# A change to a kernel

A Trainium2 kernel in raw Bass. Each change is traced through the code before it is run; then its result is given, and at the end why.

## The inputs

From the reference program:

~~~python
kernel_name = 'mk_flamingo_gated_d2_seqx_r8_7bd7d8'
~~~

The reference program's inputs, by name, type and shape:

~~~text
x: float32 [4, 256, 256]
ctx_2048: float32 [4, 256, 256]
g_xattn: float32 [2]
g_ffn: float32 [2]
L0_ffn_gate_w: float32 [256, 8]
L0_ffn_w1: float32 [8, 256, 128]
L0_ffn_b1: float32 [8, 128]
L0_ffn_w2: float32 [8, 128, 256]
L0_ffn_b2: float32 [8, 256]
L0_ffn_shared_w1: float32 [256, 256]
L0_ffn_shared_b1: float32 [256]
L0_ffn_shared_w2: float32 [256, 256]
L0_ffn_shared_b2: float32 [256]
L1_ffn_rw1: float32 [256, 128]
L1_ffn_rw2: float32 [128, 8]
L1_ffn_w1: float32 [8, 256, 1024]
L1_ffn_b1: float32 [8, 1024]
L1_ffn_w2: float32 [8, 1024, 256]
L1_ffn_b2: float32 [8, 256]
~~~

## The kernel

This version passes the check below. Parts that the changes do not touch are left out, as marked.

~~~python
from contextlib import ExitStack
import numpy as np
import concourse.bass as bass
from concourse import mybir
F32 = mybir.dt.float32
BF16 = mybir.dt.bfloat16
F16 = mybir.dt.float16
I32 = mybir.dt.int32
U32 = mybir.dt.uint32
ALU = mybir.AluOpType
ACT = mybir.ActivationFunctionType
AX = mybir.AxisListType
P = 128
# ... lines 14 to 17 left out
X_SCALE = 256.0
W_SCALE = 64.0
G_SCALE = 16.0
# ... lines 21 to 25 left out
    def __init__(self, sem, step=1):
        self.sem, self.step, self.n = sem, step, 0
# ... lines 28 to 31 left out
def flamingo(nc, x, ctx, ctx_t, gates2, gate_w, w1a, b1a, w2a, b2a, rw1, rw2, w1d, b1d, w2d, b2d, out):
    N, D = x.shape
    T = N // P
    KC = D // P
    E = gate_w.shape[2]
    B = 4
    S = N // B
    HT = T // 2
    CA = w1a.shape[1]
    with ExitStack() as stack:
        def sb(name, shape, dt):
            return stack.enter_context(nc.sbuf_tensor(name, shape, dt))
        def sem(name):
            return stack.enter_context(nc.semaphore(name))
        HEADS = 16
        DH = D // HEADS
        ROWS = len(Q_PART) * DH
        HID = w1d.shape[3]
        HC8 = HID // P
        PAIRS = 2 * N
        TILES = PAIRS // P + E - 1
# ... lines 53 to 55 left out
        ROW = D + E
        token_rows = nc.dram_tensor("token_rows", [N, ROW], U32).ap()
        k_parts = nc.dram_tensor("k_parts", [3, D, N], BF16).ap()
        W1_ = sb("W1", [P, 64 * 256], F32)
        arena = sb("arena", [P, 113 * 256], F32)
        def at(kb, shape, dt):
            size = 1
            for n in shape:
                size *= n
            words = size * mybir.dt.size(dt) // 4
            o = int(kb * 256)
            v = arena[:, o:o + words].bitcast(dt) if dt != F32 else arena[:, o:o + words]
            if len(shape) == 1:
                return v
            names = "abcd"[:len(shape)]
            return v.rearrange(f"p ({' '.join(names)}) -> p {' '.join(names)}",
                               **{c: n for c, n in zip(names, shape)})
        X = sb("X", [P, T, D], F32)
# ... lines 74 to 78 left out
        tg = sb("tg", [P, 4], F32)
# ... lines 80 to 86 left out
        KS = W1_[:, 48 * 256:60 * 256].bitcast(BF16).rearrange("p (s k n) -> p s k n", s=3, k=KC)
        KR = W1_[:, 40 * 256:48 * 256].rearrange("p (k n) -> p k n", k=KC)
# ... lines 89 to 100 left out
        after = sb("after", [P, P], F32)
        ones = sb("ones", [P, P], F32)
# ... lines 103 to 111 left out
        WM = sb("WM", [P, 2, 2, HEADS], F32)
# ... lines 113 to 118 left out
        STG = sb("STG", [P, 2, HID], F32)
# ... lines 120 to 123 left out
        RHL = at(92, [2, N], F16)
        GROUPS, LANE = 4, 32
        GB16 = at(96, [HC8, E, LANE], F16)
# ... lines 127 to 129 left out
        XR = at(106, [2, ROW], U32)
        W1S = [at(72, [2, KC, HID], F16), at(80, [2, KC, HID], F16),
               STG[:, :, :].rearrange("p i n -> p (i n)").bitcast(F16)
               .rearrange("p (s k n) -> p s k n", s=2, k=KC)]
        XRH = XR.rearrange("p q w -> p (q w)").bitcast(F16).rearrange("p (q w) -> p q w", q=2)[:, :, 0:2 * D]
        XRG = XR.rearrange("p q w -> p (q w)").bitcast(F32).rearrange("p (q w) -> p q w", q=2)[:, :, D:ROW]
        XT = at(108.25, [2, KC, 2, P], F16)
# ... lines 137 to 162 stand in the diff
        B1D = sb("B1D", [P, E, HC8], F32)
        GB = sb("GB", [P, E, HC8], F32)
        GBH = sb("GBH", [P, E, HC8], F16)
# ... lines 166 to 197 stand in the diff
        XR1 = W1_[:, 4 * 256:8 * 256].rearrange("p (t d) -> p t d", t=HT)
        XQ = W1_[:, 8 * 256:10 * 256].bitcast(BF16).rearrange("p (t d) -> p t d", t=HT)
        XQT = W1_[:, 10 * 256:12 * 256].bitcast(BF16).rearrange("p (k n) -> p k n", k=KC)
        VC = W1_[:, 12 * 256:16 * 256].rearrange("p (k n) -> p k n", k=KC)
# ... lines 202 to 224 left out
        sxw = sb("sxw", [P, T, 2, KC], F32)
        logits = LG
# ... lines 227 to 234 stand in the diff
        gates = sb("gates", [P, T, E + 1], F32)
        gates_t = at(107, [N], F32)[0:E + 1]
# ... lines 237 to 239 left out
        bank = [stack.enter_context(nc.psum_tensor(f"bank{i}", [P, 512], F32)) for i in range(8)]
# ... lines 241 to 316 left out
        s_pv = sem("values_product")
# ... lines 318 to 324 left out
        s_dw_small = sem("d_small_weights_landed")
        s_stg = [sem(f"weights_landed{i}") for i in range(2)]
        s_wscaled = sem("weights_scaled")
        s_whi = sem("weights_high")
        s_wlo = sem("weights_low")
        s_wlate = sem("late_weights_low")
        s_dconst = sem("d_constants_made")
        s_rw = sem("router_weights_split")
# ... lines 333 to 341 left out
        s_dlg = sem("router_logits")
        s_dl = sem("router_logits_less_max")
# ... lines 344 to 349 stand in the diff
        s_inv = sem("slot_tokens_product")
        s_gi = sem("slot_rows_ready")
        s_dwe = sem("expert_weights_of_tokens")
        s_rows = sem("token_rows_stored")
        s_fold = sem("group_fold_made")
        s_cg = sem("idle_outputs_by_group")
# ... lines 356 to 360 left out
        s_gb16 = sem("gelu_of_b1_spread")
        s_ce = sem("idle_outputs_product")
        s_ce_sb = sem("idle_outputs_in_sbuf")
        s_coef = sem("coefficients_ready")
# ... lines 365 to 382 left out
        ROUTED = [sum(c < E for _, c in UNITS[:n + 1]) for n in range(2 * CA)]
        SPLIT_AFTER = {2 * CA - 9: 3, 2 * CA - 7: 4, 2 * CA - 5: 5, 2 * CA - 3: 6, 2 * CA - 2: 7, 2 * CA - 1: 8}
        DOWN_BANK = (7, 5, 6, 4, 5, 6, 4, 5)
        BLOCKS = 4 * E
        ORDER = ([("w1", e) for e in range(E - 1)] + [("w2", e) for e in range(E // 2, E)]
                 + [("w1", E - 1), ("w2", 0), ("w2", 1), ("w2", 3), ("w2", 2)])
        EARLY, MIDDLE, LATE = 2 * (E - 1), 2 * (E - 1) + E, 2 * (E - 1) + E + 4
# ... lines 390 to 395 stand in the diff
            if which == "w1":
                return w1d[:, e, half], W1[:, e, 0, half], W1[:, e, 1, half]
            cs = slice(half * HC8 // 2, (half + 1) * HC8 // 2)
            flat = lambda a: a.rearrange("p c d -> p (c d)")
            return flat(w2d[:, e, cs]), W2[:, e, cs, 0], W2[:, e, cs, 1]
        @block.sync
        def _(sp):
            def load_weights(i):
                if i >= 2:
                    sp.wait_ge(s_wlo, i - 1)
                sp.dma_start(STG[:, i % 2], weight_block(i)[0]).then_inc(s_stg[i % 2], 16)
            for h in range(2):
                sp.dma_start(X[:, h * HT:(h + 1) * HT, :],
                             x[h * HT * P:(h + 1) * HT * P, :].rearrange("(t p) d -> p t d", p=P)
                             ).then_inc(s_x[h], 16)
            sp.dma_start(WRAW, w1a.rearrange("p c k h -> p (c k h)")).then_inc(s_w1raw, 16)
            sp.dma_start(W2A, w2a).then_inc(s_w2raw, 16)
            sp.dma_start(B9[:, :], b2a).then_inc(s_w2raw, 16)
            sp.dma_start(CN, ctx.rearrange("(t p) d -> p t d", p=P)).then_inc(s_ctx, 16)
            for i in range(2):
                load_weights(i)
            sp.wait_ge(s_zero, 1)
            sp.dma_start(out[N:N + P, :], HV[:, 0]).then_inc(s_fill, 16)
            sp.wait_ge(s_kparts, 1)
# ... lines 420 to 422 left out
            sp.wait_ge(s_kparts_out, 16 * KC)
# ... lines 424 to 431 left out
            sp.wait_ge(s_up, 2 * CA)
# ... lines 433 to 435 left out
            def load_minus_max(b):
                sp.wait_ge(s_nms, b + 1)
                for s in range(1, 3):
                    sp.dma_start(QST[b % 2][ROWS + s:ROWS + s + 1], NMS[s * HEADS:(s + 1) * HEADS, :]
                                 ).then_inc(s_nmrow, 16)
            load_minus_max(0)
            for i in range(12, EARLY + 2):
                load_weights(i)
            load_minus_max(1)
            for i in range(EARLY + 2, EARLY + 4):
                load_weights(i)
            for b in range(2, B):
                sp.wait_ge(s_p2, 12 * (b - 1))
                load_k_stack(b)
                for i in range(EARLY + 2 * b, EARLY + 2 * b + 2):
                    load_weights(i)
# ... lines 452 to 468 stand in the diff
                e = sp.value_load(EID[0:1, bass.ds(j, 1)], min_val=0, max_val=E - 1)
                sp.dma_start(W1S[r].rearrange("p s k n -> p (s k n)"),
                             W1[:, e].rearrange("p s k n -> p (s k n)")).then_inc(s_w1s[r], 16)
            sp.wait_ge(s_eid, 1)
            sp.wait_ge(s_wlo, BLOCKS - 2)
            for r in range(2):
                load_tile_weights(r, r, first=True)
            sp.wait_ge(s_wlate, 2)
# ... lines 477 to 479 left out
            for h in range(2):
                sp.wait_ge(s_base_used, HT * (h + 1))
                sp.dma_start(out[h * HT * P:(h + 1) * HT * P, :].rearrange("(t p) d -> p t d", p=P),
                             X[:, h * HT:(h + 1) * HT, :]).then_inc(s_out, 16)
            with sp.Fori(0, LOOPS) as i:
                for r in range(UNROLL):
                    load_tile_weights(UNROLL * i + HEAD + 2 + r, (2 + r) % 3)
            sp.wait_ge(s_out, 32)
        @block.gpsimd
        def _(pool):
            nc.gpsimd.memset(ident[:, :], 0.0).then_inc(s_pool, 1)
            nc.gpsimd.memset(neg_half[:, :], -0.5).then_inc(s_const, 1)
            nc.gpsimd.iota(iota_e[:, :], [[1, E]], base=0, channel_multiplier=0,
                           allow_small_or_imprecise_dtypes=True).then_inc(s_const, 1)
            pool.wait_ge(s_pool, 1)
            nc.gpsimd.affine_select(out=ident[:, :], in_=ident[:, :], compare_op=ALU.not_equal,
                                    fill=1.0, base=0, pattern=[[-1, P]],
                                    channel_multiplier=1).then_inc(s_const, 1)
# ... lines 498 to 502 left out
            nc.gpsimd.memset(ones[:, :], 1.0).then_inc(s_pool, 1)
            nc.gpsimd.iota(hidden_n[:, :], [[-P, 2]], base=S - 1, channel_multiplier=-1,
                           allow_small_or_imprecise_dtypes=True).then_inc(s_masks, 1)
            nc.gpsimd.memset(floor[:, :], CAUSAL_FILL).then_inc(s_pool, 1)
            pool.wait_ge(s_pool, 4)
            nc.gpsimd.affine_select(out=neg_mask[:, :], in_=neg_mask[:, :], compare_op=ALU.is_ge, fill=NEVER,
                                    base=0, pattern=[[-1, P]], channel_multiplier=1).then_inc(s_masks, 1)
            nc.gpsimd.affine_select(out=after[:, :], in_=ones[:, :], compare_op=ALU.is_gt, fill=0.0,
                                    base=0, pattern=[[-1, P]], channel_multiplier=1).then_inc(s_masks, 1)
            nc.gpsimd.affine_select(out=floor[:, 1:2], in_=floor[:, 1:2], compare_op=ALU.not_equal, fill=-3e38,
                                    base=1 - P, pattern=[[0, 1]], channel_multiplier=1).then_inc(s_masks, 1)
# ... lines 514 to 540 left out
            for k, n in pieces:
                ins = nc.gpsimd.tensor_tensor(KS[:, 2, k, n], KR[:, k, n], KS[:, 1, k, n], ALU.subtract)
            ins.then_inc(s_kparts, 1)
            def weights_low(i):
                _, hi, lo = weight_block(i)
                pool.wait_ge(s_whi, i + 1)
                for c in range(HID // D):
                    src = STG[:, i % 2, c * D:(c + 1) * D]
                    h, l = ((a[:, c * D:(c + 1) * D] if len(hi.shape) == 2 else a[:, c]) for a in (hi, lo))
                    ins = nc.gpsimd.tensor_tensor(l, src, h, ALU.subtract)
                ins.then_inc(s_wlo, 1)
# ... lines 552 to 568 left out
            pool.wait_ge(s_wlo, 9)
# ... lines 570 to 572 left out
            for i in range(9, 11):
                weights_low(i)
            for g in range(2, 4):
                estimate_rstd(4 + g, g, 2)
            for b in range(B):
                if b:
                    hidden_share(b)
                if b == B - 1:
                    estimate_rstd(10, 2, 2)
                for i in C_BLOCKS[b]:
                    if b == B - 2 and i == C_BLOCKS[b][-1]:
                        for g in range(2):
                            estimate_rstd(8 + g, g, 2)
# ... lines 586 to 595 stand in the diff
            nc.gpsimd.iota(iota_p[:, :], [[1, P]], base=0, channel_multiplier=0,
                           allow_small_or_imprecise_dtypes=True).then_inc(s_dconst, 1)
            nc.gpsimd.iota(iota_slot[:, :], [[P, TILES]], base=0, channel_multiplier=0,
                           allow_small_or_imprecise_dtypes=True).then_inc(s_dconst, 1)
            nc.gpsimd.iota(token1[:, :], [[P, T]], base=1, channel_multiplier=1,
                           allow_small_or_imprecise_dtypes=True).then_inc(s_dconst, 1)
# ... lines 602 to 608 stand in the diff
                    pool.wait_ge(s_xt_ps, j - 1)
                    pool.wait_ge(s_ws, j - 1)
                pool.indirect_dma_start(XR[:, j % 2], None, token_rows[:, :],
                                        bass.IndirectOffsetOnAxis(ap=GI[:, j:j + 1], axis=0)
                                        ).then_inc(s_xr[j % 2], 16)
            def add_to_out(j):
# ... lines 615 to 617 left out
                else:
                    pool.wait_ge(s_gi, 2)
                    pool.wait_ge(s_out, 32)
                    pool.wait_ge(s_fill, 16)
                pool.indirect_dma_start(out[:, :], bass.IndirectOffsetOnAxis(ap=SI[:, j:j + 1], axis=0),
                                        YS[:, j % 2], None, compute_op=ALU.add).then_inc(s_sc, 16)
            pool.wait_ge(s_rows, 16 * 3)
            pool.wait_ge(s_gi, 1)
# ... lines 626 to 631 left out
            pool.wait_ge(s_sc, 16 * TILES)
        @block.scalar
        def _(act):
# ... lines 635 to 640 left out
            nc.scalar.activation(tg[:, :], g_raw[:, :], ACT.Tanh).then_inc(s_tg, 1)
            def scale_ctx(h):
# ... lines 643 to 646 left out
                for k in range(KC):
                    for i in range(HT):
                        ins = nc.scalar.activation(VC[:, k, i * P:(i + 1) * P],
                                                   CT[:, k, (h * HT + i) * P:(h * HT + i + 1) * P], ACT.Copy,
                                                   scale=rw[:, h, k, i:i + 1])
                ins.then_inc(s_vc, 1)
# ... lines 653 to 704 left out
            def weights_split(i):
                weights_scale(i)
                weights_high(i)
# ... lines 708 to 788 left out
            def hidden_weight(b):
# ... lines 790 to 792 left out
                nc.scalar.activation(WM[:, b % 2].rearrange("p i h -> p (i h)"),
                                     WZ[:, b % 2].rearrange("p i h -> p (i h)"), ACT.Exp,
                                     scale=0.25).then_inc(s_wm, 1)
            def exponentials(b, u):
                n = 12 * b + u
                act.wait_ge(s_p2, n + 1)
                if n >= 6:
                    act.wait_ge(s_pv, (n - 6) // 3 + 1)
                nc.scalar.activation(PT[:, n % 6], s2_bank[n % 2][:, :], ACT.Exp, scale=0.25).then_inc(s_pt, 1)
            def store_o(b, j):
                act.wait_ge(s_pv, 4 * b + 2 * j + 2)
# ... lines 804 to 825 left out
            for b in range(B):
                steps = [(f, i) for i in C_BLOCKS[b] for f in (weights_scale, weights_high)]
                for u in range(12):
                    if b + 1 < B and 1 <= u < 5:
                        store_q(b + 1, u - 1)
                    exponentials(b, u)
                    if b == B - 1 and u < HT:
                        row_high(u)
                    if b == B - 1 and u in (7, 10):
                        rows_t_out(u // 10)
                    if u == 8:
                        store_o(b, 0)
# ... lines 838 to 850 stand in the diff
                if t == HT + 2:
                    for i in D_BLOCKS[:2]:
                        weights_split(i)
                row_high(t)
                if t == HT:
                    for src, dst in ((RW1R.rearrange("p k h -> p (k h)"), RW1[:, 0].rearrange("p k h -> p (k h)")),
                                     (RW2R[:, :], RW2[:, 0])):
                        act.wait_ge(s_dw_small, 64)
                        nc.scalar.activation(dst, src, ACT.Copy, scale=W_SCALE).then_inc(s_rwh, 1)
            for j in range(2, 4):
                rows_t_out(j)
            for h in range(2):
# ... lines 863 to 874 stand in the diff
                act.wait_ge(s_xr[q], 16 * m + 16)
# ... lines 876 to 879 left out
                for hb in range(2):
                    for c in range(4 * hb, 4 * hb + 4):
# ... lines 882 to 884 left out
                        ins = nc.scalar.activation(x, x, ACT.Gelu, bias=B1D[:, e, c:c + 1],
                                                   scale=1.0 / (X_SCALE * W_SCALE))
                    ins.then_inc(s_dg, 1)
                for hb in range(2):
# ... lines 889 to 891 left out
                    nc.scalar.activation(GDL[:, q, 0, hb * 512:(hb + 1) * 512], GD[:, q, hb * 512:(hb + 1) * 512],
                                         ACT.Copy, scale=G_SCALE).then_inc(s_dgh, 1)
            def low_out(j, q, first=False):
# ... lines 895 to 898 left out
                nc.scalar.activation(YS[:, q], bank[6 + q][:, D:2 * D], ACT.Copy,
                                     scale=WS[:, q:q + 1]).then_inc(s_ysa, 1)
            act.wait_ge(s_eid, 1)
# ... lines 902 to 914 left out
        def _(pe):
# ... lines 916 to 1205 left out
            for t in range(T):
                pe.wait_ge(s_rhl, t // HT + 1)
                for n, (a, b) in enumerate(passes):
                    mm = nc.tensor.matmul(bank[6][:, t * E:(t + 1) * E], RHL[:, a, t * P:(t + 1) * P], RW2[:, b],
# ... lines 1210 to 1246 stand in the diff
                    mm = nc.tensor.transpose(bank[1 if t < HT else 6][0:3 * E, (t % HT) * P:(t % HT + 1) * P],
                                             COEF[:, t], ident[:, :])
                mm.then_inc(s_cf_ps, 1)
# ... lines 1250 to 1274 left out
            def tile_up(j, q, r, m, first=False):
                pe.wait_ge(s_xt, j + 1)
                pe.wait_ge(s_w1s[r], 16 * m + 16)
                for hb in range(UP_BANKS):
                    if not first:
                        pe.wait_ge(s_dadd, UP_BANKS * j + hb - UP_BANKS + 1)
                    for c in (2 * hb, 2 * hb + 1):
                        o = up_bank[hb][:, (c % 2) * 2 * P:(c % 2 + 1) * 2 * P]
                        for k in range(KC):
# ... lines 1284 to 1286 left out
                            mm = nc.tensor.matmul(o[:, 0:P], W1S[r][:, 1, k, c * P:(c + 1) * P], XT[:, q, k, 0],
                                                  start=False, stop=(k == KC - 1), skip_group_check=True)
                    mm.then_inc(s_dup, 1)
            def tile_down(j, q, e, first=False):
# ... lines 1291 to 1296 left out
                for hb in range(2):
                    pe.wait_ge(s_dgl, 2 * j + hb + 1)
                    for c in range(4 * hb, 4 * hb + 4):
                        nc.tensor.matmul(bank[6 + q][:, :], GDL[:, q, 0, c * P:(c + 1) * P],
                                         W2[:, e, c].rearrange("p s d -> p (s d)"), start=(c == 0), stop=False,
                                         skip_group_check=True)
                        mm = nc.tensor.matmul(bank[6 + q][:, 0:D], GDL[:, q, 1, c * P:(c + 1) * P],
# ... lines 1304 to 1309 stand in the diff
                e = expert_of(j)
# ... lines 1311 to 1318 stand in the diff
                if j:
                    tile_down(j - 1, (j - 1) % 2, e_before, first=True)
# ... lines 1321 to 1331 left out
            for j in range(TAIL, TILES):
# ... lines 1333 to 1340 left out
        def _(dve):
            done = Count(s_dve)
            def step(instruction):
                dve.wait_ge(s_dve, done.on(instruction))
            def mark(instruction):
                return done.on(instruction)
            def here():
                dve.wait_ge(s_dve, done.n)
            v = nc.vector
            def ln_variance(h, n, size=HT):
# ... lines 1351 to 1357 left out
                v.tensor_scalar(ve[:, ts], mv[:, ts, 1], EPS, None, ALU.add).then_inc(s_ve, 1)
# ... lines 1359 to 1651 left out
            for b in range(B):
# ... lines 1653 to 1662 left out
                if b == B - 2:
                    for g in range(2):
                        ln_variance(g, 8 + g, 2)
                    dve.wait_ge(s_qt_ps, 4 * B)
# ... lines 1667 to 1681 left out
            v.scalar_tensor_tensor(out=RW1[:, 1].rearrange("p k h -> p (k h)"),
                                   in0=RW1R.rearrange("p k h -> p (k h)"), scalar=W_SCALE,
                                   in1=RW1[:, 0].rearrange("p k h -> p (k h)"),
                                   op0=ALU.mult, op1=ALU.subtract).then_inc(s_rw, 1)
            v.scalar_tensor_tensor(out=RW2[:, 1], in0=RW2R[:, :], scalar=W_SCALE, in1=RW2[:, 0],
                                   op0=ALU.mult, op1=ALU.subtract).then_inc(s_rw, 1)
            for h in range(2):
                dve.wait_ge(s_rg, h + 1)
                hi, lo = (RHL[:, s, h * 512:(h + 1) * 512] for s in range(2))
                src = R32[:, h * 512:(h + 1) * 512]
                step(v.tensor_scalar(hi, src, G_SCALE, None, ALU.mult))
# ... lines 1693 to 1779 stand in the diff
                    dve.wait_ge(s_dup, UP_BANKS * (j - 1))
# ... lines 1781 to 1801 stand in the diff
                                ALU.mult).then_inc(s_cg_sb, 1)
                dve.wait_ge(s_cf_ps, 1)
# ... lines 1804 to 1808 left out
            def add_idle_shares():
                for t in range(T):
                    dve.wait_ge(s_base, t // 2 + 1)
                    v.scalar_tensor_tensor(out=X[:, t], in0=bank[7 if t % 4 < 2 else 1][:, t % 2 * D:(t % 2 + 1) * D],
                                           scalar=tg[:, 3:4], in1=X[:, t], op0=ALU.mult,
                                           op1=ALU.add).then_inc(s_base_used, 1)
            def add_halves(j, q, first=False):
# ... lines 1816 to 1818 left out
                for hb in range(UP_BANKS):
# ... lines 1820 to 1822 left out
                    v.tensor_reduce(half, o, AX.X, ALU.add).then_inc(s_dadd, 1)
            def split_hidden(j, q, hb):
                dve.wait_ge(s_dgh, 2 * j + hb + 1)
                hi, lo = (GDL[:, q, s, hb * 512:(hb + 1) * 512] for s in range(2))
                v.scalar_tensor_tensor(out=lo, in0=GD[:, q, hb * 512:(hb + 1) * 512], scalar=G_SCALE, in1=hi,
                                       op0=ALU.mult, op1=ALU.subtract).then_inc(s_dgl, 1)
            def tile_out(j, q):
                dve.wait_ge(s_ysa, j + 1)
                v.scalar_tensor_tensor(out=YS[:, q], in0=bank[6 + q][:, 0:D], scalar=WS[:, q:q + 1], in1=YS[:, q],
                                       op0=ALU.mult, op1=ALU.add).then_inc(s_ys, 1)
# ... lines 1833 to 1903 left out
~~~

## The check

Each version is built for the chip and then run in the instruction-level simulator with its race detector on. The run must end, and the outputs must be finite and agree with the reference within bounds. A version can fail by a data race, a semaphore race, a deadlock, NaN or inf, wrong values, a read of memory that it has not written, or a refusal by the build. The simulator fills memory that was never written with NaN and refuses most reads of bytes that still belong to an earlier tile.

## Change 1, to the kernel above

~~~diff
--- before.py
+++ after.py
@@ -137,26 +137,23 @@
         YS = at(110.25, [2, D], F32)
         AOH = at(88, [2 * T, P], F16)
         BOH = at(92, [2 * T, TILES], F16)
-        E01 = at(93, [2 * T, TILES], F32)
         EOF_ = at(94.5, [TILES, E], F32)
-        GIF = at(95.25, [TILES], F32)
         SIZ = at(95.375, [TILES], F32)
-        SIF = at(95.5, [TILES], F32)
         iota_p = sb("iota_p", [P, P], F16)
         iota_slot = sb("iota_slot", [P, TILES], F32)
         token1 = sb("token1", [P, T], F32)
         spare1 = sb("spare1", [P, 1], F32)
         fold = sb("fold", [P, 2 * E], F32)
-        SMOD = sb("SMOD", [P, 2, T], U32)
-        SMODF = sb("SMODF", [P, 2, T], F32)
-        SDIVF = sb("SDIVF", [P, 2, T], F32)
+        SMOD = sb("SMOD", [P, T, 2], U32)
+        SMODF = sb("SMODF", [P, T, 2], F32)
+        SDIVF = sb("SDIVF", [P, T, 2], F32)
         DWE = at(95.75, [T, E], F32)
         GI = sb("GI", [P, TILES], U32)
         SI = sb("SI", [P, TILES], U32)
         WS = sb("WS", [P, 2], F32)
         GD = at(64, [2, HID], F32)
         GDL = at(88, [2, 2, HID], F16)
-        RW1R = at(97.5, [KC, P], F32)
+        RW1R = at(89, [KC, P], F32)
         RW1 = at(111, [2, KC, P], F16)
         RW2R = sb("RW2R", [P, E], F32)
         RW2 = sb("RW2", [P, 2, E], F16)
@@ -166,32 +163,28 @@
         GBL = sb("GBL", [P, E, HC8], F16)
         before_b = sb("before_b", [P, P], BF16)
         ones_b = sb("ones_b", [P, P], BF16)
-        iota_tile = sb("iota_tile", [P, TILES], F32)
-        iota_full = sb("iota_full", [P, T], F32)
         LG = at(112, [T, E], F32)
         LM = sb("LM", [P, T], F32)
-        PR = at(112.25, [T, E], F32)
+        GAP = at(93, [T, E + 1], F32)
+        PR = at(93.5, [T, E + 1], F32)
+        RS = sb("RS", [P, T], F32)
         DTOP = sb("DTOP", [P, T, 8], F32)
         DTOPI = sb("DTOPI", [P, T, 8], U32)
         DTOPF = sb("DTOPF", [P, T, 2], F32)
         M01 = at(112.5, [T, 2, E], F32)
         M01B = sb("M01B", [P, T, 2, E], BF16)
         MSB = sb("MSB", [P, T, E], BF16)
-        NE01 = sb("NE01", [P, 2, E], F32)
-        NE = sb("NE", [P, E], F32)
-        USED = sb("USED", [P, E, T], F32)
-        NT = sb("NT", [P, E], F32)
-        ENDT = sb("ENDT", [P, E], F32)
-        BASE = sb("BASE", [P, E], F32)
+        NT = sb("NT", [P, E], U32)
+        ENDT = sb("ENDT", [P, E + 1], F32)
         SLOTQ = sb("SLOTQ", [P, T, E], F32)
-        SLOTM = sb("SLOTM", [P, 2, T, E], F32)
-        SLOTF = sb("SLOTF", [P, 2, T], F32)
-        SLOT = sb("SLOT", [P, 2, T], U32)
+        SLOTM = sb("SLOTM", [P, T, 2, E], F32)
+        SLOT = sb("SLOT", [P, T, 2], U32)
+        IDLE = at(94, [T, 2, E], F32)
         EIDF = sb("EIDF", [P, TILES], F32)
         EID = sb("EID", [P, TILES], I32)
         ACTV = sb("ACTV", [P, 2, E], F32)
         COEF = sb("COEF", [P, T, 3 * E], F32)
-        CF = sb("CF", [P, 2, T, E], F32)
+        CF = sb("CF", [P, T, 2, E], F32)
         WKD = sb("WKD", [P, 2, T], F32)
         CT = W1_[:, 24 * 256:32 * 256].rearrange("p (k n) -> p k n", k=KC)
         XC = W1_[:, 0:4 * 256].rearrange("p (t d) -> p t d", t=HT)
@@ -227,8 +220,8 @@
         top = DTOP
         topi = DTOPI
         topf = DTOPF
-        mask0 = CF[:, 0]
-        mask1 = CF[:, 1]
+        mask0 = CF[:, :, 0]
+        mask1 = CF[:, :, 1]
         z12 = sb("z12", [P, T], F32)
         th = sb("th", [P, T], F32)
         wk = WKD
@@ -344,6 +337,9 @@
         s_ex = sem("router_exponentials")
         s_m = sem("choice_masks")
         s_rank = sem("ranks_counted")
+        s_ne01 = sem("choices_counted")
+        s_warm = sem("exponential_table_loaded")
+        s_gbz = sem("gelu_spread_cleared")
         s_slot = sem("slots_ready")
         s_eid = sem("tile_experts_ready")
         s_onehot = sem("slot_one_hots_ready")
@@ -390,6 +386,7 @@
         C_BLOCKS = [range(EARLY - 3, EARLY + 2), range(EARLY + 2, EARLY + 5), range(EARLY + 5, MIDDLE),
                     range(MIDDLE, MIDDLE + 4)]
         SPLIT_FROM = (2, 2, 2, 4)
+        SPLIT_UNTIL = (12, 12, 12, 8)
         D_BLOCKS = range(MIDDLE + 4, BLOCKS)
         def weight_block(i):
             (which, e), half = ORDER[i // 2], i % 2
@@ -452,17 +449,20 @@
                 load_minus_max(b)
             for i in range(MIDDLE, D_BLOCKS[0]):
                 load_weights(i)
-            for i in D_BLOCKS:
-                load_weights(i)
-            for h in range(2):
+            def store_token_rows(h):
                 sp.wait_ge(s_dhl, HT * (h + 1))
                 sp.wait_ge(s_dhhi, HT * (h + 1))
                 sp.dma_start(token_rows[h * HT * P:(h + 1) * HT * P, 0:D].rearrange("(t p) w -> p t w", p=P),
                              DHL[:, h * HT:(h + 1) * HT].rearrange("p t s d -> p t (s d)").bitcast(U32)
                              ).then_inc(s_rows, 16)
-            sp.wait_ge(s_dwe, 1)
-            sp.dma_start(token_rows[:, D:ROW].rearrange("(t p) e -> p t e", p=P),
-                         DWE[:, :, :].bitcast(U32)).then_inc(s_rows, 16)
+            for i in D_BLOCKS[:2]:
+                load_weights(i)
+            store_token_rows(0)
+            for i in D_BLOCKS[2:4]:
+                load_weights(i)
+            store_token_rows(1)
+            for i in D_BLOCKS[4:]:
+                load_weights(i)
             def load_tile_weights(j, r, first=False):
                 if not first:
                     sp.wait_ge(s_dup, UP_BANKS * (j - 2))
@@ -586,10 +586,7 @@
                     weights_low(i)
                 if b == 0:
                     hidden_share(b)
-            nc.gpsimd.iota(iota_tile[:, :], [[1, TILES]], base=0, channel_multiplier=0,
-                           allow_small_or_imprecise_dtypes=True).then_inc(s_dconst, 1)
-            nc.gpsimd.iota(iota_full[:, :], [[P, T]], base=0, channel_multiplier=0,
-                           allow_small_or_imprecise_dtypes=True).then_inc(s_dconst, 1)
+            nc.gpsimd.memset(ENDT[:, 0:1], 0.0).then_inc(s_dconst, 1)
             nc.gpsimd.tensor_copy(ones_b[:, :], ones[:, :]).then_inc(s_dconst, 1)
             nc.gpsimd.affine_select(out=before_b[:, :], in_=ones[:, :], compare_op=ALU.is_gt, fill=0.0,
                                     base=0, pattern=[[1, P]], channel_multiplier=-1).then_inc(s_dconst, 1)
@@ -602,7 +599,11 @@
             nc.gpsimd.iota(spare1[:, :], [[1, 1]], base=N + 1, channel_multiplier=1,
                            allow_small_or_imprecise_dtypes=True).then_inc(s_dconst, 1)
             estimate_rstd(11, 3, 2)
-            for i in D_BLOCKS[:-2]:
+            for i in D_BLOCKS[:2]:
+                weights_low(i)
+            pool.wait_ge(s_pv, 4 * B)
+            nc.gpsimd.memset(GB16.rearrange("p c e x -> p (c e x)").bitcast(F32), 0.0).then_inc(s_gbz, 1)
+            for i in D_BLOCKS[2:-2]:
                 weights_low(i)
             def gather_rows(j):
                 if j >= 2:
@@ -838,13 +839,15 @@
                     if u == 10 and b + 1 < B:
                         store_minus_max(b + 1)
                         hidden_weight(b + 1)
-                    if steps and u >= SPLIT_FROM[b]:
+                    if steps and SPLIT_FROM[b] <= u < SPLIT_UNTIL[b]:
                         f, i = steps.pop(0)
                         f(i)
                 store_o(b, 1)
                 if b + 2 < B:
                     repeat_parts(b + 2)
             act.dma_start(RW1R, rw1).then_inc(s_dw_small, 16)
+            for i in C_BLOCKS[B - 1][2:]:
+                weights_split(i)
             act.wait_ge(s_hv, T)
             act.dma_start(B24[2 * E:3 * E, :], b2d).then_inc(s_dw_small, 16)
             for t in range(HT, T):
@@ -863,12 +866,18 @@
                 act.wait_ge(s_r, h + 1)
                 nc.scalar.activation(R32[:, h * 512:(h + 1) * 512], bank[4 + h][:, :], ACT.Gelu,
                                      scale=1.0 / (X_SCALE * W_SCALE)).then_inc(s_rg, 1)
+                (weights_high if h else weights_scale)(D_BLOCKS[2])
+            nc.scalar.activation(WM[:, 0, 0, 0:2], tg[:, 0:2], ACT.Exp).then_inc(s_warm, 1)
+            act.wait_ge(s_dl, 2)
+            act.wait_ge(s_warm, 1)
+            nc.scalar.activation(PR[:, :, :], GAP[:, :, :], ACT.Exp,
+                                 scale=1.0 / (G_SCALE * W_SCALE)).then_inc(s_ex, 1)
             nc.scalar.activation(GB[:, :, :], B1D[:, :, :], ACT.Gelu).then_inc(s_gb, 1)
-            weights_split(D_BLOCKS[2])
-            act.wait_ge(s_dl, 1)
-            nc.scalar.activation(PR[:, :, :], LG[:, :, :], ACT.Exp,
-                                 scale=1.0 / (G_SCALE * W_SCALE)).then_inc(s_ex, 1)
-            for i in D_BLOCKS[3:]:
+            weights_split(D_BLOCKS[3])
+            act.wait_ge(s_dwe, 1)
+            act.dma_start(token_rows[:, D:ROW].rearrange("(t p) e -> p t e", p=P),
+                          DWE[:, :, :].bitcast(U32)).then_inc(s_rows, 16)
+            for i in D_BLOCKS[4:]:
                 weights_split(i)
             def tile_gelu(j, q, m, first=False):
                 e = act.value_load(EID[0:1, bass.ds(j, 1)], min_val=0, max_val=E - 1)
@@ -1210,37 +1219,45 @@
                                           start=(n == 0), stop=(n == 2))
             mm.then_inc(s_dlg, 1)
             pe.wait_ge(s_m, 1)
-            pe.wait_ge(s_dconst, 8)
+            pe.wait_ge(s_dconst, 7)
+            for t in range(T):
+                nc.tensor.matmul(bank[5][:, 0:E], ones_b[:, :], MSB[:, t], start=t == 0, stop=t == T - 1)
             rank = bank[4][:, 0:T * E]
             nc.tensor.matmul(rank, before_b[:, :], MSB[:, :, :].rearrange("p t e -> p (t e)"),
                              start=True, stop=False, skip_group_check=True)
             for t in range(T - 1):
-                nc.tensor.matmul(rank[:, (t + 1) * E:].rearrange("p (t e) -> p t e", e=E), ones_b[:, :],
-                                 MSB[:, t:t + 1].broadcast_to([P, T - 1 - t, E]), start=False,
-                                 stop=t == T - 2, skip_group_check=True)
+                mm = nc.tensor.matmul(rank[:, (t + 1) * E:].rearrange("p (t e) -> p t e", e=E), ones_b[:, :],
+                                      MSB[:, t:t + 1].broadcast_to([P, T - 1 - t, E]), start=False,
+                                      stop=t == T - 2, skip_group_check=True)
+            mm.then_inc(s_rank, 1)
+            pe.wait_ge(s_m, 2)
             for t in range(T):
-                mm = nc.tensor.matmul(bank[5][:, 0:2 * E], ones_b[:, :],
+                mm = nc.tensor.matmul(bank[3][:, 0:2 * E], ones_b[:, :],
                                       M01B[:, t].rearrange("p k e -> p (k e)"), start=t == 0, stop=t == T - 1)
-            mm.then_inc(s_rank, 1)
-            pe.wait_ge(s_onehot, 3)
+            mm.then_inc(s_ne01, 1)
             for i in range(2 * T):
-                mm = nc.tensor.matmul(bank[6][:, 0:TILES], AOH[:, i], BOH[:, i], start=i == 0, stop=i == 2 * T - 1)
+                if i % 4 == 0:
+                    pe.wait_ge(s_onehot, 2 + i // 4)
+                mm = nc.tensor.matmul(bank[6][:, T * E:T * E + TILES], AOH[:, i], BOH[:, i],
+                                      start=i == 0, stop=i == 2 * T - 1)
             mm.then_inc(s_inv, 1)
-            def idle_outputs():
-                pe.wait_ge(s_gb16, 2)
-                pe.wait_ge(s_wlo, BLOCKS - 2)
-                pe.wait_ge(s_wlate, 2)
-                for n in range(E // GROUPS):
+            def idle_outputs(n):
+                if n:
+                    pe.wait_ge(s_gb16, 2)
+                    pe.wait_ge(s_wlo, BLOCKS - 2)
+                else:
+                    pe.wait_ge(s_wlate, 2)
+                if True:
                     for c in range(HC8):
                         for s in range(2):
                             for g in range(GROUPS):
                                 e = E // GROUPS * g + n
                                 mm = nc.tensor.matmul(bank[7][LANE * g:LANE * (g + 1), 0:D], GB16[:, c, e], W2[:, e, c, s],
-                                                 start=(n == 0 and c == 0 and s == 0),
-                                                 stop=(n == 1 and c == HC8 - 1 and s == 1),
+                                                 start=(n == 1 and c == 0 and s == 0),
+                                                 stop=(n == 0 and c == HC8 - 1 and s == 1),
                                                  skip_group_check=True)
-                                if e == E - 1 and c == HC8 - 1 and s == 1:
-                                    mm.then_inc(s_cg, 1)
+                if n == 0:
+                    mm.then_inc(s_cg, 1)
             def transpose_coefficients():
                 pe.wait_ge(s_coef, 1)
                 for t in range(T):
@@ -1304,6 +1321,8 @@
                                               W2[:, e, c, 0], start=False, stop=(c == HC8 - 1),
                                               skip_group_check=True)
                 mm.then_inc(s_dd, 1)
+            idle_outputs(1)
+            transpose_coefficients()
             pe.wait_ge(s_eid, 1)
             transpose_tile(0, 0, 0, first=True)
             for j in range(HEAD):
@@ -1311,8 +1330,7 @@
                 tile_up(j, j % 2, j % 3, j // 3, first=j == 0)
                 transpose_tile(j + 1, (j + 1) % 2, (j + 1) // 2)
                 if j == 0:
-                    idle_outputs()
-                    transpose_coefficients()
+                    idle_outputs(0)
                     fold_groups()
                 if j == 1:
                     idle_shares()
@@ -1693,87 +1711,85 @@
                 v.scalar_tensor_tensor(out=lo, in0=src, scalar=G_SCALE, in1=hi,
                                        op0=ALU.mult, op1=ALU.subtract).then_inc(s_rhl, 1)
             dve.wait_ge(s_dlg, 1)
-            step(v.tensor_copy(LG[:, :, :].rearrange("p t e -> p (t e)"), bank[6][:, 0:T * E]))
-            step(v.tensor_reduce(LM[:, :], LG[:, :, :], AX.X, ALU.max))
-            v.tensor_tensor(LG[:, :, :], LG[:, :, :], LM[:, :].unsqueeze(2).broadcast_to([P, T, E]),
+            logit = bank[6][:, 0:T * E].rearrange("p (t e) -> p t e", e=E)
+            for t in range(T):
+                mark(v.max(DTOP[:, t], logit[:, t]))
+            here()
+            v.tensor_tensor(GAP[:, :, 0:E], logit, DTOP[:, :, 0:1].broadcast_to([P, T, E]),
                             ALU.subtract).then_inc(s_dl, 1)
-            dve.wait_ge(s_ex, 1)
-            step(v.tensor_reduce(LM[:, :], PR[:, :, :], AX.X, ALU.add))
-            step(v.reciprocal(LM[:, :], LM[:, :]))
-            step(v.tensor_tensor(PR[:, :, :], PR[:, :, :], LM[:, :].unsqueeze(2).broadcast_to([P, T, E]), ALU.mult))
+            v.tensor_tensor(GAP[:, :, E], DTOP[:, :, 1], DTOP[:, :, 0], ALU.subtract).then_inc(s_dl, 1)
             for t in range(T):
-                mark(v.max(DTOP[:, t], PR[:, t]))
+                mark(v.max_index(DTOPI[:, t], DTOP[:, t], logit[:, t]))
             here()
-            for t in range(T):
-                mark(v.max_index(DTOPI[:, t], DTOP[:, t], PR[:, t]))
-            here()
-            step(v.tensor_copy(DTOPF[:, :, :], DTOPI[:, :, 0:2]))
             for k in range(2):
                 mark(v.tensor_tensor(M01[:, :, k], iota_e[:, :].unsqueeze(1).broadcast_to([P, T, E]),
-                                     DTOPF[:, :, k:k + 1].broadcast_to([P, T, E]), ALU.is_equal))
+                                     DTOPI[:, :, k:k + 1].broadcast_to([P, T, E]), ALU.is_equal))
             here()
-            mark(v.tensor_copy(M01B[:, :, :, :].rearrange("p t k e -> p (t k e)"),
-                               M01[:, :, :, :].rearrange("p t k e -> p (t k e)")))
             v.tensor_tensor(MSB[:, :, :], M01[:, :, 0], M01[:, :, 1], ALU.add).then_inc(s_m, 1)
-            here()
-            for k in range(2):
-                mark(v.tensor_scalar(WKD[:, k], DTOP[:, :, k], tg[:, 3:4], 1.0 / (G_SCALE * W_SCALE),
-                                     ALU.mult, ALU.mult))
-            here()
-            for k in range(2):
-                mark(v.tensor_tensor(SLOTM[:, k], M01[:, :, k], WKD[:, k].unsqueeze(2).broadcast_to([P, T, E]), ALU.mult))
-            here()
-            v.tensor_tensor(DWE[:, :, :], SLOTM[:, 0], SLOTM[:, 1], ALU.add).then_inc(s_dwe, 1)
-            dve.wait_ge(s_dwe, 1)
+            v.tensor_copy(M01B[:, :, :, :].rearrange("p t k e -> p (t k e)"),
+                          M01[:, :, :, :].rearrange("p t k e -> p (t k e)")).then_inc(s_m, 1)
+            dve.wait_ge(s_ex, 1)
+            step(v.tensor_reduce(LM[:, :], PR[:, :, 0:E], AX.X, ALU.add))
+            step(v.reciprocal(DTOPF[:, :, 0], LM[:, :]))
+            mark(v.tensor_tensor(DTOPF[:, :, 1], PR[:, :, E], DTOPF[:, :, 0], ALU.mult))
+            step(v.tensor_scalar(RS[:, :], DTOPF[:, :, 0], tg[:, 3:4], 1.0 / (G_SCALE * W_SCALE), ALU.mult, ALU.mult))
+            v.tensor_tensor(DWE[:, :, :], PR[:, :, 0:E], RS[:, :].unsqueeze(2).broadcast_to([P, T, E]),
+                            ALU.mult).then_inc(s_dwe, 1)
             dve.wait_ge(s_rank, 1)
-            step(v.tensor_copy(NE01[:, :, :].rearrange("p k e -> p (k e)"), bank[5][:, 0:2 * E]))
-            step(v.tensor_tensor(NE[:, :], NE01[:, 0], NE01[:, 1], ALU.add))
-            dve.wait_ge(s_dconst, 8)
-            step(v.tensor_tensor(USED[:, :, :], NE[:, :].unsqueeze(2).broadcast_to([P, E, T]),
-                                 iota_full[:, :].unsqueeze(1).broadcast_to([P, E, T]), ALU.is_gt))
-            step(v.tensor_reduce(NT[:, :], USED[:, :, :], AX.X, ALU.add))
-            step(v.tensor_tensor_scan(ENDT[:, :], ones[:, 0:E], NT[:, :], 0.0, ALU.mult, ALU.add))
-            step(v.tensor_tensor(BASE[:, :], ENDT[:, :], NT[:, :], ALU.subtract))
-            step(v.tensor_scalar(BASE[:, :], BASE[:, :], float(P), None, ALU.mult))
+            step(v.tensor_scalar(NT[:, :], bank[5][:, 0:E], float(P - 1), None, ALU.add))
+            step(v.tensor_scalar(NT[:, :], NT[:, :], 0xFF80, None, ALU.bitwise_and))
+            dve.wait_ge(s_dconst, 7)
+            step(v.tensor_tensor_scan(ENDT[:, 1:E + 1], ones[:, 0:E], NT[:, :], 0.0, ALU.mult, ALU.add))
             step(v.tensor_tensor(SLOTQ[:, :, :], bank[4][:, 0:T * E].rearrange("p (t e) -> p t e", e=E),
-                                 BASE[:, :].unsqueeze(1).broadcast_to([P, T, E]), ALU.add))
-            for k in range(2):
-                mark(v.tensor_tensor(SLOTM[:, k], M01[:, :, k], SLOTQ[:, :, :], ALU.mult))
-            here()
-            step(v.tensor_reduce(SLOTF[:, :, :], SLOTM[:, :, :, :], AX.X, ALU.add))
-            step(v.tensor_copy(SLOT[:, :, :], SLOTF[:, :, :]))
+                                 ENDT[:, 0:E].unsqueeze(1).broadcast_to([P, T, E]), ALU.add))
+            step(v.tensor_tensor(SLOTM[:, :, :, :], M01[:, :, :, :],
+                                 SLOTQ[:, :, :].unsqueeze(2).broadcast_to([P, T, 2, E]), ALU.mult))
+            with nc.allow_low_precision("slot numbers are below 2 ** 12"):
+                step(v.tensor_reduce(SLOT[:, :, :], SLOTM[:, :, :, :], AX.X, ALU.add))
             step(v.tensor_scalar(SMOD[:, :, :], SLOT[:, :, :], P - 1, None, ALU.bitwise_and))
-            step(v.tensor_copy(SMODF[:, :, :], SMOD[:, :, :]))
-            step(v.tensor_tensor(SDIVF[:, :, :], SLOTF[:, :, :], SMODF[:, :, :], ALU.subtract))
-            flat2 = lambda a: a[:, :, :].rearrange("p k t -> p (k t)")
-            step(v.tensor_tensor(E01, iota_slot[:, :].unsqueeze(1).broadcast_to([P, 2 * T, TILES]),
-                                 flat2(SDIVF).unsqueeze(2).broadcast_to([P, 2 * T, TILES]), ALU.is_equal))
-            v.tensor_tensor(AOH, iota_p[:, :].unsqueeze(1).broadcast_to([P, 2 * T, P]),
-                            flat2(SMODF).unsqueeze(2).broadcast_to([P, 2 * T, P]), ALU.is_equal).then_inc(s_onehot, 1)
-            for k in range(2):
-                v.tensor_tensor(BOH[:, k * T:(k + 1) * T], E01[:, k * T:(k + 1) * T],
-                                token1[:, :].unsqueeze(2).broadcast_to([P, T, TILES]), ALU.mult).then_inc(s_onehot, 1)
-            step(v.tensor_tensor(EOF_, iota_tile[:, :].unsqueeze(2).broadcast_to([P, TILES, E]),
-                                 ENDT[:, :].unsqueeze(1).broadcast_to([P, TILES, E]), ALU.is_ge))
+            mark(v.tensor_copy(SMODF[:, :, :], SMOD[:, :, :]))
+            step(v.tensor_tensor(SDIVF[:, :, :], SLOT[:, :, :], SMOD[:, :, :], ALU.subtract))
+            flat2 = lambda a: a[:, :, :].rearrange("p t k -> p (t k)")
+            v.tensor_tensor(BOH, iota_slot[:, :].unsqueeze(1).broadcast_to([P, 2 * T, TILES]),
+                            flat2(SDIVF).unsqueeze(2).broadcast_to([P, 2 * T, TILES]), ALU.is_equal).then_inc(s_onehot, 1)
+            for i in range(2 * T):
+                ins = v.tensor_scalar(AOH[:, i], iota_p[:, :], SMODF[:, i // 2, i % 2:i % 2 + 1],
+                                      token1[:, i // 2:i // 2 + 1], ALU.is_equal, ALU.mult)
+                if i % 4 == 3:
+                    ins.then_inc(s_onehot, 1)
+            step(v.tensor_tensor(EOF_, iota_slot[:, :].unsqueeze(2).broadcast_to([P, TILES, E]),
+                                 ENDT[:, 1:E + 1].unsqueeze(1).broadcast_to([P, TILES, E]), ALU.is_ge))
             step(v.tensor_reduce(EIDF[:, :], EOF_, AX.X, ALU.add))
-            step(v.tensor_scalar(EIDF[:, :], EIDF[:, :], float(E - 1), None, ALU.min))
-            v.tensor_copy(EID[:, :], EIDF[:, :]).then_inc(s_eid, 1)
+            v.tensor_scalar(EID[:, :], EIDF[:, :], float(E - 1), None, ALU.min).then_inc(s_eid, 1)
             dve.wait_ge(s_inv, 1)
-            slot_token1 = bank[6][:, 0:TILES]
-            step(v.tensor_scalar(GIF, slot_token1, -1.0, 0.0, ALU.add, ALU.max))
-            v.tensor_copy(GI[:, :], GIF).then_inc(s_gi, 1)
+            slot_token1 = bank[6][:, T * E:T * E + TILES]
+            v.tensor_scalar(GI[:, :], slot_token1, -1.0, 0.0, ALU.add, ALU.max).then_inc(s_gi, 1)
             step(v.tensor_scalar(SIZ, slot_token1, 0.0, spare1[:, 0:1], ALU.is_equal, ALU.mult))
-            step(v.scalar_tensor_tensor(out=SIF, in0=slot_token1, scalar=-1.0, in1=SIZ,
-                                        op0=ALU.add, op1=ALU.add))
-            v.tensor_copy(SI[:, :], SIF).then_inc(s_gi, 1)
+            v.scalar_tensor_tensor(out=SI[:, :], in0=slot_token1, scalar=-1.0, in1=SIZ,
+                                   op0=ALU.add, op1=ALU.add).then_inc(s_gi, 1)
             dve.wait_ge(s_gb, 1)
             step(v.tensor_scalar(GBH[:, :, :], GB[:, :, :], G_SCALE, None, ALU.mult))
             step(v.scalar_tensor_tensor(out=GBL[:, :, :], in0=GB[:, :, :], scalar=G_SCALE, in1=GBH[:, :, :],
                                         op0=ALU.mult, op1=ALU.subtract))
-            step(v.memset(GB16.rearrange("p c e x -> p (c e x)").bitcast(F32), 0.0))
+            dve.wait_ge(s_gbz, 1)
             for s, part in enumerate((GBH, GBL)):
                 spread = GB16.rearrange("p c e x -> p c (e x)")[:, :, s * E::LANE + 1]
                 v.tensor_copy(spread, part[:, :, :].rearrange("p e c -> p c e")).then_inc(s_gb16, 1)
+            dve.wait_ge(s_ne01, 1)
+            step(v.tensor_scalar(ACTV[:, :, :].rearrange("p k e -> p (k e)"), bank[3][:, 0:2 * E], 0.0, None, ALU.is_gt))
+            chosen = DTOPF[:, :, :].unsqueeze(3).broadcast_to([P, T, 2, E])
+            mark(v.tensor_tensor(SLOTM[:, :, :, :], M01[:, :, :, :], chosen, ALU.mult))
+            step(v.tensor_tensor(CF[:, :, :, :], ACTV[:, :, :].unsqueeze(1).broadcast_to([P, T, 2, E]), chosen, ALU.mult))
+            step(v.tensor_tensor(IDLE[:, :, :, :], CF[:, :, :, :], SLOTM[:, :, :, :], ALU.subtract))
+            for r in range(2):
+                mark(v.tensor_tensor(COEF[:, :, r * E:(r + 1) * E], IDLE[:, :, 0], IDLE[:, :, 1], ALU.add))
+            v.tensor_tensor(COEF[:, :, 2 * E:3 * E], CF[:, :, 0], CF[:, :, 1], ALU.add).then_inc(s_coef, 1)
+            here()
+            for i in D_BLOCKS[-2:]:
+                _, hi, lo = weight_block(i)
+                dve.wait_ge(s_whi, i + 1)
+                v.tensor_tensor(lo, STG[:, i % 2].rearrange("p (c d) -> p c d", d=D), hi,
+                                ALU.subtract).then_inc(s_wlate, 1)
             def rows_t(j, q, first=False):
                 dve.wait_ge(s_xt_ps, j + 1)
                 if not first:
@@ -1781,21 +1797,6 @@
                 v.tensor_copy(XT[:, q].rearrange("p k s n -> p (k s n)"),
                               bank[0][:, :].bitcast(F16)[:, q * 4 * P:(q + 1) * 4 * P]).then_inc(s_xt, 1)
             rows_t(0, 0, first=True)
-            step(v.tensor_scalar(ACTV[:, :, :], NE01[:, :, :], 0.0, None, ALU.is_gt))
-            for k in range(2):
-                step(v.tensor_scalar(CF[:, k], M01[:, :, k], -1.0, 1.0, ALU.mult, ALU.add))
-                step(v.tensor_tensor(CF[:, k], CF[:, k], ACTV[:, k].unsqueeze(1).broadcast_to([P, T, E]), ALU.mult))
-                step(v.tensor_tensor(CF[:, k], CF[:, k], DTOP[:, :, k:k + 1].broadcast_to([P, T, E]), ALU.mult))
-                step(v.tensor_tensor(SLOTM[:, k], M01[:, :, k], DTOP[:, :, k:k + 1].broadcast_to([P, T, E]), ALU.mult))
-            for r in range(2):
-                mark(v.tensor_tensor(COEF[:, :, r * E:(r + 1) * E], CF[:, 0], CF[:, 1], ALU.add))
-            step(v.tensor_tensor(SLOTQ[:, :, :], SLOTM[:, 0], SLOTM[:, 1], ALU.add))
-            v.tensor_tensor(COEF[:, :, 2 * E:3 * E], COEF[:, :, 0:E], SLOTQ[:, :, :], ALU.add).then_inc(s_coef, 1)
-            for i in D_BLOCKS[-2:]:
-                _, hi, lo = weight_block(i)
-                dve.wait_ge(s_whi, i + 1)
-                v.tensor_tensor(lo, STG[:, i % 2].rearrange("p (c d) -> p c d", d=D), hi,
-                                ALU.subtract).then_inc(s_wlate, 1)
             def idle_outputs_out():
                 dve.wait_ge(s_cg, 1)
                 v.tensor_scalar(BX[:, :], bank[7][:, 0:D], 1.0 / (G_SCALE * W_SCALE), None,
~~~

### Trace

1. The hunks, in order.
   - Layout: E01, GIF, SIF go; SMOD, SMODF, SDIVF become [T,2]; RW1R moves from 97.5 to 89; GAP, PR, IDLE are placed at 93, 93.5, 94; NT becomes U32, ENDT gains a column, CF and SLOTM are reordered.
   - mask0/mask1 become CF[:, :, k]. Three semaphores are added: s_ne01, s_warm, s_gbz.
   - SPLIT_UNTIL appears. SP interleaves the row stores with the weight loads.
   - Pool: one memset replaces two iotas, and GB16 is cleared early.
   - ACT: splits are reordered, Exp is warmed up, the DWE store moves here.
   - PE: counts go to banks 5 and 3, the inverse to bank 6 at column T*E, idle_outputs is cut in two, transpose_coefficients moves earlier.
   - DVE: the routing chain is rewritten; coefficients and late weights precede rows_t(0).

2. Sizes come from the code. `bank[6 + q][:, D:2 * D]` fills a 512-word bank, so D=256 and KC=2. The choice vectors fit E=8, T=8, HID=1024, giving TILES=23 and BLOCKS=32. These are the numbers used below.

3. Does the new arena layout overlap live data? RHL spans 92–96 KiB. BOH takes 736 bytes from 92, GAP 288 from 93, PR 288 from 93.5, IDLE 512 from 94 to 94.5, EOF_ 736 from 94.5 to 95.22, SIZ 92 from 95.375, DWE 256 from 95.75 to 96. None overlap. All are written after `dve.wait_ge(s_dlg, 1)`, the last PE read of RHL; ACT writes PR after s_dl. GDL (88–96) is reused only behind the gathers, which need s_gi and s_rows at 48. Disjoint, and ordered on reuse.

4. RW1R now occupies 89–90, inside AOH (88–92). ACT and DVE read it to make RW1; DVE writes AOH only after `dve.wait_ge(s_rg, h + 1)`, and ACT posts s_rg behind PE's s_r, which waits for s_rw. Its DMA is issued after `store_o(b, 1)`, which waits s_pv at 16, all value products. Any occupant of 88–92 other than AOH and GDL is declared in left-out lines. The printed accesses are ordered.

5. GB16 spans 96–100. RW1R used to sit at 97.5–98.5, so clearing it early would have hit RW1R; the move removes that. Pool waits `s_pv, 4 * B` before the memset, and DVE waits `s_gbz, 1` before the spread writes. Other tenants of 96–100 are not printed.

6. Do the weight blocks still advance? EARLY=14, MIDDLE=22, D_BLOCKS=26..31. For b=3, `SPLIT_FROM[b] <= u < SPLIT_UNTIL[b]` gives u=4..7: four steps, blocks 22 and 23. `C_BLOCKS[B - 1][2:]` adds 24 and 25. Then 26 and 27 at t=HT+2, 28 scaled at h=0 and raised at h=1, 29 after GB, then 30 and 31. Every block is split once, in order. SP loads 28 after s_wlo reaches 27, 30 after 29; Pool lowers 26–29 and DVE lowers 30 and 31.

7. Is there a cycle through the stores? `store_token_rows(0)` needs s_dhl and s_dhhi at 4; SP has loaded 26 and 27 by then. `store_token_rows(1)` needs 8, and ACT's later row_high calls need only 26 and 27 split. ACT waits s_dl at 2, which DVE reaches without s_ex; DVE then waits s_ex. ACT waits s_dwe only after posting s_ex. No cycle. s_rows is still waited on only at 48, the full count from SP twice and ACT once.

8. s_dconst: memset ENDT, ones_b, before_b, iota_p, iota_slot, token1, spare1 make 7. Both printed waits ask for 7, all increments from Pool. ENDT[:, 0:1] is therefore written before SLOTQ reads it.

9. Routing values. DTOP holds raw logits, GAP the differences; Exp carries the old 1/(G_SCALE*W_SCALE). Top weights become 1/sum and exp(second gap)/sum, as softmax gives. DWE now holds all experts, but the row for a slot uses its own expert's column. NT=(count+127)&0xFF80 rounds up to 128: count 0 gives 0, 129 gives 256. ENDT[0:E] is then the slot base, and `iota_slot >= ENDT[1:]` compares slots with slots.

10. Inverse product: AOH[:, i] carries (iota_p == SMOD)·token1, BOH[:, i] the tile one-hot; both index i=2t+k. Token values reach 1024, exact in F16. PE waits 2 at i=0, 3 at 4, 5 at 12; DVE posts one for BOH and four for AOH, 5 in all. Empty slots give 0, so GI=0 and SI=N+p, a spare row. The two pointer scalars are both F32; the Trainium skill's Vector page requires them to have the same dtype.

11. Operands: logits in PSUM are the only PSUM input of `max`, `max_index` and the subtraction. SLOT's U32 reduction is inside `allow_low_precision`. GI, SI and EID convert integral values on output.

12. PSUM. The inverse's start at bank 6 clears bits, not data, as the Trainium skill's PSUM page states, and max_index finished before `s_onehot` rose. The coefficient transposes reuse bank 6 after s_coef, later in the DVE queue than SI's read. Bank 3 is read by ACTV before s_coef. Could tile_up(0) overwrite it, since `first` skips s_dadd? PE runs `transpose_coefficients()` first and waits s_coef there, so even an up-bank at 3 is behind the read.

13. idle_outputs(1) covers e=1,3,5,7, whose W2 needs s_wlo 30; blocks 30 and 31 are expert 2, in the n=0 call, which waits s_wlate at 2. Its start is at n=1, c=0, s=0 per quadrant. Between the calls come transposes in banks 1, 6 and 0 and tile_up; tile_down is not reached at j=0. The printed operations between them put no start in bank 7, and s_cg rises once at the end.

14. Coefficients: IDLE = ACTV·w − M01·w, exactly zero for a chosen active expert, and the third block sums ACTV·w, equal to idle plus chosen. The old formulas give the same. DVE posts s_coef before waiting for s_whi 31 and 32, which ACT supplies without PE. The warm-up writes WM[:, 0]; Pool's b=2 hidden_share lies behind s_wlo, which gated later loads ACT consumed.

15. No fault follows from the printed lines. The riskiest new access is tile_up(0) after the bank-3 count, closed by `pe.wait_ge(s_coef, 1)`. What remains is unprinted tenants of 88–100 KiB and of bank 3. The forecast is a pass.

Verdict before the run: it passes the check (chance of passing: 76 in 100).

### Result

The version passed the check. It also gave the right result on a Trainium2 chip.

## Why change 1 passed

A near version failed with a data race:

~~~text
RaceCondition: Single-core race (core 0)
READ(arena) without proper synchronization with prior op WRITE(arena) which is Pool instruction #179, but this READ is only synchronized with Pool instructions through #170.
Prior Instruction I-666 :  PL Memset wait:S[values_product]>=16 out=[dt.float32@arena_set+24576:[[28928, 128], [1, 1024]]] mode=Const constant=0  update:S[gelu_spread_cleared]++1
[cut]
~~~

From that version to this one:

~~~diff
--- before.py
+++ after.py
@@ -154,5 +154,5 @@
         GD = at(64, [2, HID], F32)
         GDL = at(88, [2, 2, HID], F16)
-        RW1R = at(97.5, [KC, P], F32)
+        RW1R = at(89, [KC, P], F32)
         RW1 = at(111, [2, KC, P], F16)
         RW2R = sb("RW2R", [P, E], F32)
~~~

The change moves the zeroing of `GB16` from the DVE queue to Pool, behind `weights_low` of `D_BLOCKS[:2]` and `pool.wait_ge(s_pv, 4 * B)`; neither wait is on DVE's read of `RW1R`. `GB16 = at(96, ...)` is 8·8·32 F16 values, 4 KiB, so it covers 96–100 KiB. The near version kept `RW1R = at(97.5, [KC, P], F32)`, 1 KiB at 97.5–98.5, inside that range.

Its message names the Pool Memset at word 24576 (96·256), 1024 words, waiting on `values_product` 16. It also names an arena READ ordered only with Pool instructions through #170, while the Memset is #179. The reader is not printed, but the one line that differs moves `RW1R`, so it is a read of `RW1R`. The ACT Copy at `t == HT` comes before the Memset: the `weights_low` calls in front of the Memset wait on `s_whi` for blocks 26 and 27, which ACT splits only at `t == HT + 2`. Of the printed reads that leaves the DVE `scalar_tensor_tensor` that takes `RW1R` as `in0`.

In the kernel before the change, `step(v.memset(GB16...` stood in the DVE queue behind that read. `RW1R = at(89, [KC, P], F32)` gives 89–90 instead, outside the Memset.

Of the tenants whose placement is printed, the new overlap is with AOH (88–92) and later GDL. DVE writes AOH after its own `RW1R` read and after `dve.wait_ge(s_rg, h + 1)`, which ACT posts later in its queue than its Copy. The skill's PSUM page calls ACT's queue strict FIFO, so s_rg covers its Copy; DVE's own read is covered through s_rw, which PE waits for before it posts s_r, and ACT waits for s_r before it posts s_rg. `dve.wait_ge(s_gbz, 1)` then orders the spread writes after the Memset. The deciding rule, that a READ needs proper synchronization with another engine's prior WRITE of the same bytes, comes from the message.

The trace in hindsight. The forecast was right. Step 5 decided it: it placed `RW1R` inside 96–100, said that clearing early "would have hit RW1R", and found that the move removes this. Step 4 checked the new place against AOH. The recount agrees: E=8, TILES=23, AOH 4 KiB, BOH 736 bytes, seven `s_dconst` increments, five `s_onehot` increments, blocks 26 to 31 in `D_BLOCKS`. Steps 4, 5 and 12 left open the unprinted tenants of 88–100 KiB and the members of `up_bank`; step 9 relied on unprinted code for the expert column. The passing run shows no fault there under the checker, and the chip result was right as well.

To carry over. When a clear of an overlaid buffer moves to another engine's queue, recompute its byte range and check every tenant whose readers the old queue position had ordered before it. If a tenant is moved away, check the readers and next writer at its new address too.
